# A change to a kernel

A Trainium2 kernel in raw Bass. Each change is traced through the code before it is run; then its result is given, and at the end why.

## The inputs

From the reference program:

~~~python
kernel_name = 'mk_xattn_ffn_d2_seqx_r2_39b8f1'
~~~

The reference program's inputs, by name, type and shape:

~~~text
x: float32 [4, 2048, 512]
ctx_1024: float32 [4, 128, 512]
mask_Bx1xSxS2_bf0: bool [4, 1, 2048, 128]
L0_xattn_Wq: float32 [512, 512]
L0_xattn_bq: float32 [512]
L0_xattn_Wk: float32 [512, 512]
L0_xattn_bk: float32 [512]
L0_xattn_Wv: float32 [512, 512]
L0_xattn_bv: float32 [512]
L0_xattn_Wo: float32 [512, 512]
L0_xattn_bo: float32 [512]
L0_xattn_temperature: float32 [16, 1, 1]
L0_ffn_w1: float32 [2048, 512]
L0_ffn_b1: float32 [2048]
L0_ffn_w2: float32 [512, 2048]
L0_ffn_b2: float32 [512]
L1_xattn_wq_w: float32 [512, 512]
L1_xattn_wq_b: float32 [512]
L1_xattn_wk_w: float32 [512, 512]
L1_xattn_wk_b: float32 [512]
L1_xattn_wv_w: float32 [512, 512]
L1_xattn_wv_b: float32 [512]
L1_xattn_wo_w: float32 [512, 512]
L1_xattn_wo_b: float32 [512]
L1_xattn_ln_g: float32 [512]
L1_xattn_ln_b: float32 [512]
L1_ffn_weight: float32 [512, 512]
L1_ffn_aux_weight1: float32 [512, 512]
L1_ffn_aux_weight2: float32 [512, 512]
L1_ffn_bias: float32 [512]
~~~

## The kernel

This version passes the check below. Parts that the changes do not touch are left out, as marked.

~~~python
import itertools
from contextlib import ExitStack
from typing import NamedTuple
import numpy as np
import concourse.bass as bass
from concourse import mybir
F32, F32R, BF16, U8 = mybir.dt.float32, mybir.dt.float32r, mybir.dt.bfloat16, mybir.dt.uint8
ALU = mybir.AluOpType
ACT = mybir.ActivationFunctionType
AX = mybir.AxisListType.X
RMAX = bass.bass_isa.ReduceOp.max
P = 128
NB, SEQ, D, KEYS = 4, 2048, 512, 128
# ... lines 14 to 16 left out
KC = D // P
FC = F // P
TPG = 4
GPB = SEQ // (TPG * P)
TPB = TPG * GPB
# ... lines 22 to 26 left out
MAGIC = 12582912.0
def f32(ap):
    return ap.bitcast(F32)
# ... lines 30 to 32 left out
    def wait_ge(self, e, i):
        if not isinstance(i, int) or i >= 0:
            e.wait_ge(self.sem, (i + 1) * self.unit)
def row(ap, i):
# ... lines 37 to 39 left out
    return ap[bass.ds(i, 1)].rearrange(f"z a {' '.join(names)} -> (z a) {' '.join(names)}")
def three(e, out, a, b, first, last):
    (ah, al), (bh, bl) = a, b
    e.matmul(out, ah, bh, start=first, stop=False)
    e.matmul(out, ah, bl, start=False, stop=False)
    return e.matmul(out, al, bh, start=False, stop=last)
def cut(i):
    return slice(i * P, i * P + P)
def prepare(nc, A, scr, ident, identb):
    with ExitStack() as ctx:
        def sb(name, shape, dt=F32):
            return ctx.enter_context(nc.sbuf_tensor("p_" + name, shape, dt))
        def ev(name, unit=1):
            return Event(scr["sem"]("p_" + name), unit)
        bank = [ctx.enter_context(nc.psum_tensor(f"p_bank{i}", [P, 512], F32)) for i in range(6)]
        bankb = [ctx.enter_context(nc.psum_tensor(f"p_bankb{i}", [P, 1024], BF16)) for i in range(2)]
        raw = [scr["xb"][1], sb("raw", [P, KC, D]), scr["xb"][0]]
        slot = [scr["wo"], scr["wq"], [sb(f"slot{h}", [P, KC, D], F32R) for h in "hl"]]
        ctxT = [sb(f"ctxT{h}", [P, KC, NB * KEYS], F32R) for h in "hl"]
        t1 = ctxT
        k1 = [sb(f"k1{h}", [P, NB, D], F32R) for h in "hl"]
        v1 = [sb(f"v1{h}", [P, NB, D], F32R) for h in "hl"]
        stage = [sb(f"stage{i}", [P, D]) for i in range(4)]
        outs = [[sb(f"outs{i}{h}", [P, D], F32R) for h in "hl"] for i in range(4)]
        bd = [[[sb(f"bd{i}{c}{h}", [P, P], F32R) for h in "hl"] for c in range(KC)] for i in range(2)]
        bdf = [sb(f"bdf{i}", [P, P]) for i in range(KC)]
# ... lines 66 to 80 stand in the diff
            return A["L0_ffn_w1"][i * D:(i + 1) * D, :].rearrange("(j p) n -> p j n", p=P)
        def w2_rows(i):
# ... lines 83 to 118 stand in the diff
        e_centred, e_share, e_eye = ev("centred"), ev("share"), ev("eye")
        small = [(cols[:, 0, :], A["L0_xattn_bk"].rearrange("(c p) -> p c", p=P)),
# ... lines 121 to 136 stand in the diff
            def turn(q):
                which, i = divmod(q, 4)
                e_quant.wait_ge(e, q)
                e_identb.wait_ge(e, 0)
                for h in range(2):
                    e_turned.wait_ge(e, 2 * (q - 1) + h)
                    for m in (2 * h, 2 * h + 1):
                        for j in range(4):
                            part = qb[q % 3][:, m, cut(j)] if which else qb[q % 3][:, j, cut(m)]
# ... lines 146 to 153 stand in the diff
                e_stlo.wait_ge(e, 12 + b)
                for c in range(KC):
# ... lines 156 to 177 stand in the diff
                for c in range(KC):
                    e_bdl.wait_ge(e, KC * b + c)
# ... lines 180 to 211 stand in the diff
            def chunks():
                for q in range(KC):
                    for n, dst in ((0, ctxT), (1, slot[0])):
                        e_first[n][q].wait_ge(e, 0)
                        e.activation(dst[0][:, q, :], raw[n][:, q, :], ACT.Copy).then_inc(*e_chi)
            def weight(j, p_read):
                i = W_LOAD[j]
                if j == W_CENTRED:
                    e_centred.wait_ge(e, 0)
                else:
                    e_raw[i % ring].wait_ge(e, nth(i))
                e_prod.wait_ge(e, p_read)
                e.activation(slot[W_SLOT[j]][0][:], raw[i % ring][:], ACT.Copy).then_inc(*e_whi)
            def turned(q):
                which, i = divmod(q, 4)
                for h in range(2):
                    e_turn.wait_ge(e, 2 * q + h)
                    if which and h == 0:
                        e_wst[i % 2].wait_ge(e, i // 2 - 1)
                    ms = slice(2 * h, 2 * h + 2)
# ... lines 232 to 238 stand in the diff
                e_prod.wait_ge(e, p)
                e.activation(dst, bank[p % 6][:], ACT.Copy).then_inc(*e_half_hi)
            def blocks(b):
                for c in range(KC):
                    e_gone.wait_ge(e, by_dve[place["bd"][KC * b + c]])
# ... lines 244 to 273 stand in the diff
                else:
                    e_prod.wait_ge(e, place["mb"][b - 1])
                for c in range(KC):
# ... lines 277 to 283 stand in the diff
                    p = place["m"][KC * b + i]
                    e_prod.wait_ge(e, p)
                    if n < 4:
                        e_stlo.wait_ge(e, 12 + n)
                    else:
                        e_mout[n % 4].wait_ge(e, n // 4 - 1)
# ... lines 290 to 306 stand in the diff
        @block.vector
        def _(e):
            steps = [0]
            def chunks():
                for q in range(KC):
                    for n, dst in ((0, ctxT), (1, slot[0])):
                        e_chi.wait_ge(e, 2 * q + n)
                        e.tensor_tensor(dst[1][:, q, :], raw[n][:, q, :], f32(dst[0][:, q, :]), ALU.subtract).then_inc(*e_clo)
            def weight(j):
                i, dst = W_LOAD[j], slot[W_SLOT[j]]
                e_whi.wait_ge(e, j)
                e.tensor_tensor(dst[1][:], raw[i % ring][:], f32(dst[0][:]), ALU.subtract).then_inc(*e_wlo)
# ... lines 319 to 332 stand in the diff
                steps[0] += 1
            def quantise(q):
                which, i = divmod(q, 4)
                r, scale = raw[Q_LOAD[q] % ring], scr["sw2" if which else "sw1"]
                n, lo = (1, i) if which else (4, 4 * i)
                src = r[:].rearrange("p j n -> p (j n)") if which else r[:]
                inv = am[:, 1, lo:lo + n]
                e_raw[Q_LOAD[q] % ring].wait_ge(e, nth(Q_LOAD[q]))
                after(e.tensor_reduce(am[:, 0, lo:lo + n], src, AX, ALU.max, apply_absolute_value=True))
# ... lines 342 to 355 stand in the diff
                e_sthi.wait_ge(e, n - 4)
# ... lines 357 to 363 stand in the diff
                p = place[kind][i]
                e_half_hi.wait_ge(e, n)
                e.tensor_tensor(dst[1], bank[p % 6][:], f32(dst[0]), ALU.subtract).then_inc(*e_gone)
            def blocks(b):
# ... lines 368 to 379 stand in the diff
            e_zeroed.wait_ge(e, 0)
            for j in range(4):
# ... lines 382 to 436 stand in the diff
            for i in range(TPG):
                last = e.bn_stats(st[:, i, :], x0[:, i, :])
            last.then_inc(*e_bn)
# ... lines 440 to 442 left out
            last.then_inc(*e_mv)
            e_mv.wait_ge(e, 0)
            e.tensor_scalar(rs[:, 0:TPG], mv[:, :, 1], LN_EPS, None, ALU.add).then_inc(*e_var)
# ... lines 446 to 454 stand in the diff
            weight(9)
        @block.gpsimd
        def _(e):
            e.memset(ident[:], 0.0).then_inc(*e_zero)
            e_zero.wait_ge(e, 0)
            e.affine_select(out=ident[:], in_=ident[:], compare_op=ALU.not_equal, fill=1.0, base=0, pattern=[[-1, P]],
                            channel_multiplier=1).then_inc(*e_ident)
            e_ident.wait_ge(e, 0)
            e.tensor_copy(identb[:], ident[:]).then_inc(*e_identb)
# ... lines 464 to 469 stand in the diff
            for n in range(8):
                if n >= 4:
                    e_send[n % 4].wait_ge(e, 1)
                low(n, [x[:] for x in outs[n % 4]])
            for b in range(NB):
                low(8 + b, [x[:, b, :] for x in k1])
            for b in range(NB):
                low(12 + b, [x[:, b, :] for x in v1])
            for b in range(NB):
                for i in range(KC):
                    n = (KC + 1) * b + i
                    e_copied.wait_ge(e, KC * b + i)
                    e.tensor_tensor(stage[n % 4][:, cut(i)], stage[n % 4][:, cut(i)], ident[:], ALU.add).then_inc(*e_eye)
# ... lines 483 to 486 left out
        def _(e):
            def load(i):
                r = i % ring
                free = i - ring
                if free in W_LOAD:
                    e_wlo.wait_ge(e, W_LOAD.index(free))
                elif free in Q_LOAD:
                    e_quant.wait_ge(e, Q_LOAD.index(free))
                elif free >= 0:
# ... lines 496 to 502 stand in the diff
                    e.dma_start(scr["kt"][:, h, :, c, :].rearrange("b p n -> p b n"),
                                f32(outs[c][h][:]).rearrange("p (b n) -> p b n", b=NB)).then_inc(*e_send[c])
            def send_v(b):
                e_stlo.wait_ge(e, 4 + b)
                for h in range(2):
                    e.dma_start(scr["v"][b, h], f32(outs[b][h][:])).then_inc(*e_send[b])
            def send_m(b):
                for i in range(KC + 1):
# ... lines 511 to 513 left out
                    else:
                        e_gone.wait_ge(e, by_dve[place["mb"][b]])
                    e.dma_start(scr["m"][b, :, i, :], stage[n % 4][:]).then_inc(*e_mout[n % 4])
            def send_w2(i):
                u = i % 2
                e_turned.wait_ge(e, 2 * (4 + i) + 1)
                e.dma_start(scr["w2_dram"][:, :, cut(i)], wst[u][:].rearrange("p m (j n) -> p (m j) n", j=4)).then_inc(*e_wst[u])
            for q in range(KC):
# ... lines 522 to 554 stand in the diff
            for i in range(KC):
                e_gone.wait_ge(e, by_dve[place["wc"][i]])
                for h in range(2):
                    e.dma_start(scr["wc"][h, :, i, :], f32(outs[i][h][:])).then_inc(*e_send[i])
            for i in range(4):
                e_send[i].wait_ge(e, 5)
# ... lines 561 to 563 left out
            e_raw[20 % ring].wait_ge(e, nth(20))
            e_raw[21 % ring].wait_ge(e, nth(21))
def body_steps(e, fn, before, after, per=TPB):
    for kk in range(-before, per):
        fn(0, kk)
    with e.Fori(1, NB - 1) as b:
        for kk in range(per):
            fn(b, kk)
    for kk in range(per + after):
        fn(NB - 1, kk)
def there(b, off, per=TPB):
    return not isinstance(b, int) or 0 <= b * per + off < NB * per
def attend(nc, A, scr, ident):
    with ExitStack() as ctx:
        def sb(name, shape, dt=F32):
            return ctx.enter_context(nc.sbuf_tensor("a_" + name, shape, dt))
        def ev(name, unit=1):
            return Event(scr["sem"]("a_" + name), unit)
# ... lines 582 to 599 left out
        bq = sb("bq", [P, KC])
# ... lines 601 to 609 left out
        mvb = sb("mvb", [P, TPB, 2])
        mxb, rsb = sb("mxb", [P, TPB]), sb("rsb", [P, TPB])
        e_const, e_b = ev("const"), ev("bias", 16)
# ... lines 613 to 621 left out
        e_pv, e_vl, e_vs, e_chi, e_clo = ev("pv"), ev("vl"), ev("vs"), ev("chi"), ev("clo")
        e_o, e_xo, e_x1, e_bn1, e_st1 = ev("o"), ev("xbo"), ev("x1"), ev("bn1"), ev("stats1")
        e_mk = ev("mxkept")
        e_ve, e_half, e_v1, e_r1 = ev("var"), ev("half"), ev("var1"), ev("rstd1")
# ... lines 626 to 631 stand in the diff
            return idle_bank[kk + XT] if opening(b, kk) else x_bank
        def last_group(w):
            return isinstance(w, int) and w >= NT - 4
# ... lines 635 to 643 left out
        def _(e):
            def xt(b, kk):
                o = kk + XT
                if not there(b, o):
# ... lines 648 to 651 left out
                if there(b, kk + QUERY):
                    e_qlo.wait_ge(e, b * TPB + kk + QUERY)
                elif not opening(b, kk):
                    e_xlo.wait_ge(e, b * TPB + o - 1)
                bank = x_bank_of(b, kk)
                for t in range(TPG):
                    last = e.transpose(bank[:, t * P:t * P + P], xb[g % 2][:, t, k * P:k * P + P], ident[:])
                last.then_inc(*e_xt)
            def scores(b, kk, t):
                if not there(b, kk):
# ... lines 662 to 741 left out
        def _(e):
# ... lines 743 to 751 left out
            def exp(b, kk, t):
# ... lines 753 to 755 left out
                for j in range(4):
                    last = e.activation(pr[:, t, j, :], s_bank[t][:, j * P:j * P + P], ACT.Exp,
                                        bias=nmax[kk % 2][:, t, j:j + 1], accum_out=sums[kk % 2][:, t, j:j + 1])
# ... lines 759 to 806 left out
        def _(e):
# ... lines 808 to 814 left out
            def smax(b, kk, t):
# ... lines 816 to 818 left out
                e.tensor_reduce(nmax[kk % 2][:, t, :], s_bank[t][:].rearrange("p (j n) -> p j n", j=4),
                                           AX, ALU.max, negate=True).then_inc(*e_max)
            def rc(b, kk, t):
                if not there(b, kk):
# ... lines 823 to 825 left out
            def plo(b, kk, slot):
                o, t = tile(b, kk, slot)
                if not there(b, o):
                    return
                e_phi.wait_ge(e, 4 * (b * TPB + o) + t)
                at = slice(t * P, t * P + P)
                e.tensor_tensor(pT[1][:, :, at], pt_bank[t % 2][:].rearrange("p (j n) -> p j n", j=4),
                                           f32(pT[0][:, :, at]), ALU.subtract).then_inc(*e_plo)
            def qlo(b, kk):
                o = kk + QUERY
                if not there(b, o):
# ... lines 837 to 841 left out
                e.scalar_tensor_tensor(out=qT[o % 2][1][:], in0=x_bank[:], scalar=bq[:, c:c + 1],
                                                  in1=f32(qT[o % 2][0][:]), op0=ALU.add, op1=ALU.subtract).then_inc(*e_qlo)
            def vsum(b, kk):
                o = kk - VALUE
                if not there(b, o):
                    return
                u = b * TPB + o
                e_clo.wait_ge(e, u - 1)
                for i in range(2):
                    e_vl.wait_ge(e, 2 * u + i)
                    at = slice(64 * i, 64 * i + 64)
                    e.tensor_tensor(cs[at, :], v_bank[i][at, :], vl[at, :], ALU.add).then_inc(*e_vs)
            def x1(b, kk):
                o = kk - ADD
# ... lines 856 to 864 stand in the diff
                e.tensor_tensor_reduce(out=xr[o % 4][:], in0=out_bank(w)[:], in1=xr[o % 4][:], scale=1.0, scalar=-3.0e38,
                                       op0=ALU.add, op1=ALU.max, accum_out=mxb[:, o % TPB:o % TPB + 1]).then_inc(*e_x1)
            def x1_stats(b, kk):
                o = kk - ADD
                if not there(b, o):
# ... lines 870 to 873 left out
                e_bn1.wait_ge(e, w)
                e.memset(tick[:], 0.0)
                e.bn_aggr(mvb[:, o % TPB, :], st1[:]).then_inc(*e_st1)
# ... lines 877 to 888 stand in the diff
                    return
                g, G = o // 4, b * GPB + o // 4
                if isinstance(G, int) and G == 0:
# ... lines 892 to 901 left out
            def norm(b, kk):
                o = kk + NORM
                if o % 4 or not there(b, o):
# ... lines 905 to 909 left out
                for t in range(TPG):
                    last = e.tensor_scalar(xb[g % 2][:, t, :], xb[g % 2][:, t, :], mv[g % 2][:, t, 0:1],
                                           rs[g % 2][:, t:t + 1], ALU.subtract, ALU.mult)
                last.then_inc(*e_xn)
            def step(b, kk):
# ... lines 915 to 933 left out
                plo(b, kk, 2)
                smax(b, kk, 3)
# ... lines 936 to 942 stand in the diff
            e.memset(eps[:], LN_EPS).then_inc(*e_half)
            e_half.wait_ge(e, 0)
# ... lines 945 to 950 left out
            def prob(b, kk, t):
                if not there(b, kk):
# ... lines 953 to 955 left out
                e.tensor_tensor(p, p, rcp[kk % 2][:, t, :].unsqueeze(2).to_broadcast([P, 4, KEYS]), ALU.mult).then_inc(*e_pn)
            def xbo(b, kk):
                o = kk - WO
                if not there(b, o):
                    return
                e_xr[o % 4].wait_ge(e, b * (TPB // 4) + o // 4)
                e.tensor_tensor(xr[o % 4][:], xr[o % 4][:], bo[:], ALU.add).then_inc(*e_xo)
            def clo(b, kk):
                o = kk - VALUE
                if not there(b, o):
# ... lines 966 to 968 left out
                e.tensor_tensor(cT[g % 2][1][:, c, :], cs[:], f32(cT[g % 2][0][:, c, :]), ALU.subtract).then_inc(*e_clo)
            def rstd(b, kk):
                o = kk + LN_B
                if o % 4 or not there(b, o):
# ... lines 973 to 980 left out
            def rstd1(b, kk):
# ... lines 982 to 998 left out
        def _(e):
            def load(b, kk):
                o = kk + LOAD
                if o % 4 or not there(b, o):
                    return
                g, G = o // 4, b * GPB + o // 4
                if isinstance(G, int) and G < 2:
                    return
                e_xt.wait_ge(e, 4 * (G - 2) + 3)
                e.dma_start(xb[g % 2][:], row(x_g, G)).then_inc(*e_x[g % 2])
# ... lines 1009 to 1019 left out
            def vals(b, kk):
# ... lines 1021 to 1025 left out
                for h in range(2):
                    src = row(scr["v"], B)[h].rearrange("p (c j n) -> p c j n", c=KC, j=4)
                    for j in range(4):
                        at = 64 * (h ^ (j // 2)) + 32 * (j % 2)
# ... lines 1030 to 1055 left out
def rest(nc, A, scr, ident, identb, out):
    with ExitStack() as ctx:
        def sb(name, shape, dt=F32):
            return ctx.enter_context(nc.sbuf_tensor("f_" + name, shape, dt))
        def ev(name, unit=1):
            return Event(scr["sem"]("f_" + name), unit)
# ... lines 1062 to 1072 left out
        w1, w2, wc, rows, hm = (scr[n] for n in ("w1", "w2", "wch", "rows", "hmax"))
        hq = [w1[:].rearrange("p k (f n) -> p (k f) n", n=512),
              room[:, 0:8, :].bitcast(BF16).rearrange("p a (b n) -> p (a b) n", b=2)]
        xn2, xn3, V = ([room[:, i + j, :] for j in range(2)] for i in (8, 10, 12))
        square, row2 = room[:, 14, :], room[:, 15, :]
        RING, HR = 8, 4
# ... lines 1079 to 1083 left out
        ring = sb("ring", [P, RING, D])
        X = [ring[:, i, :] for i in range(RING)]
# ... lines 1086 to 1095 left out
        e_step, e_top, e_all, e_scale, e_bias = ev("step"), ev("top"), ev("all"), ev("scale"), ev("bias")
# ... lines 1097 to 1133 left out
        def _(e):
# ... lines 1135 to 1170 left out
            def turn(w, e_in, e_read, src, bank, e_done):
                if not 0 <= w < NT:
                    return
                e_in.wait_ge(e, w)
                e_read.wait_ge(e, w - 1)
                for k in range(KC):
                    last = e.transpose(bank[:, cut(k)], src[w % 2][:, cut(k)], ident[:])
                last.then_inc(*e_done)
# ... lines 1179 to 1219 left out
        def _(e):
            def relu(u):
# ... lines 1222 to 1225 left out
                for t in range(TPG):
                    at = slice(TPG * u + t, TPG * u + t + 1)
# ... lines 1228 to 1318 left out
        def _(e):
            steps = itertools.count()
            mean, rstd = scr["mean1"], scr["rstd1"]
            def after(ins):
                ins.then_inc(*e_step)
                e_step.wait_ge(e, next(steps))
            def quantise(u):
                if u >= NG:
                    return
                e_relu.wait_ge(e, u - 1)
                e_t.wait_ge(e, 2 * (u - 2) + 1)
                e.tensor_scalar(xn[u % 2][:], xb[u % 2][:], MAGIC, MAGIC, ALU.add, ALU.subtract).then_inc(*e_xn)
# ... lines 1331 to 1350 left out
            def rounded(n):
# ... lines 1352 to 1427 left out
            after(e.tensor_tensor(mx[:], scr["mx1"][:], mean[:], ALU.subtract))
# ... lines 1429 to 1436 left out
            e.scalar_tensor_tensor(out=scr["qb"][:], in0=mean[:], scalar=-1.0, in1=scr["qa"][:],
                                   op0=ALU.mult, op1=ALU.mult).then_inc(*e_scale)
# ... lines 1439 to 1501 left out
        def _(e):
# ... lines 1503 to 1531 left out
            def biased(w):
                if not 0 <= w < NT:
                    return
                e_xn2.wait_ge(e, w)
                e.tensor_tensor(X[w % RING], X[w % RING], rows[:, 1, :], ALU.add).then_inc(*e_xb)
# ... lines 1537 to 1552 left out
        def _(e):
# ... lines 1554 to 1561 left out
            def keep(u, s):
                if u == group(0) or 4 * (NG - 1 - u) + s in AT_HAND:
                    return
                e_mx.wait_ge(e, PAIRS * u + 2 * s + 1)
                e.dma_start(scr["hidden"][4 * u + s], hf[s][:]).then_inc(*e_keep[s])
# ... lines 1567 to 1582 left out
            def load(w):
                if not 0 <= w < NT:
                    return
                e_out[w % RING].wait_ge(e, w // RING - 1)
                if 4 <= w < 8:
                    e_hq.wait_ge(e, 1)
                e.dma_start(X[w % RING], scr["x1"][TPG * group(w // 4) + w % 4]).then_inc(*e_x[w % RING])
# ... lines 1590 to 1633 left out
def program(nc, A, out):
    def dram(name, shape, dt=F32):
        return nc.dram_tensor(name, shape, dt).ap()
    with ExitStack() as ctx:
        def sb(name, shape, dt=F32):
            return ctx.enter_context(nc.sbuf_tensor(name, shape, dt))
        scr = {"sem": lambda name: nc.alloc_semaphore(name=name)}
# ... lines 1641 to 1647 left out
        scr["mean1"], scr["rstd1"], scr["mx1"] = (sb(n, [P, NT]) for n in ("mean1", "rstd1", "mx1"))
        ident, identb = sb("ident", [P, P]), sb("identb", [P, P], BF16)
        scr["w1"] = sb("w1", [P, KC, F], BF16)
        with ExitStack() as early:
            for name in ("wq", "wo"):
                scr[name] = [early.enter_context(nc.sbuf_tensor(f"{name}{h}", [P, KC, D], F32R)) for h in "hl"]
            scr["xb"] = [early.enter_context(nc.sbuf_tensor(f"xb{i}", [P, TPG, D], F32)) for i in range(2)]
# ... lines 1655 to 1663 left out
        scr["rows"] = sb("rows", [P, 3, D])
# ... lines 1665 to 1689 left out
~~~

## The check

Each version is built for the chip and then run in the instruction-level simulator with its race detector on. The run must end, and the outputs must be finite and agree with the reference within bounds. A version can fail by a data race, a semaphore race, a deadlock, NaN or inf, wrong values, a read of memory that it has not written, or a refusal by the build. The simulator fills memory that was never written with NaN and refuses most reads of bytes that still belong to an earlier tile. The race detector takes semaphore waits and drains, with what follows from them, as order. Queue order serves between TensorE's matmuls and transposes, except in the row-tile case below; on another engine it does not order a compute instruction's write after an earlier compute instruction's read, whatever the distance. It also counts as data races, when nothing orders them, two engines on one PSUM bank and 32-partition quadrant, reads included; two matmuls from different row tiles of one tiling mode into one bank and quadrant; and two Pool instructions in which different Q7 cores both read or both write the same 16 partitions, the cores being counted from each operand's start partition. A wait on an engine's compute instruction covers its earlier compute instructions. Most reads of SBUF or PSUM bytes last written under another tensor's name are refused, padding included.

## Change 1, to the kernel above

~~~diff
--- before.py
+++ after.py
@@ -66,15 +66,14 @@
         diag = sb("diag", [P, P])
         cols = sb("cols", [P, 4, KC])
         bqrep = [sb(f"bqrep{h}", [P, KC, P], F32R) for h in "hl"]
-        bqf = sb("bqf", [P, KC, P])
+        dg = sb("dg", [P, KC, P])
         rows = sb("rows", [P, 3, D])
         qb = [sb(f"qb{i}", [P, 4, D], BF16) for i in range(3)]
         wst = [sb(f"wst{i}", [P, 4, D], BF16) for i in range(2)]
         am = sb("am", [P, 2, FC])
-        means, share = sb("means", [P, KC + 1]), sb("share", [P, 1])
+        means, share, whole = sb("means", [P, KC + 1]), sb("share", [P, 1]), sb("whole", [P, 1])
         ones = sb("ones", [P, P])
         st, mv, rs = sb("st", [P, TPG, 6]), sb("mv", [P, TPG, 2]), sb("rs", [P, 2 * TPG])
-        dg = bqf
         def plain(name):
             return A[name].rearrange("(c p) n -> p c n", p=P)
         def w1_rows(i):
@@ -83,36 +82,36 @@
             return A["L0_ffn_w2"][i * P:(i + 1) * P, :].rearrange("p (j n) -> p j n", j=4)
         x_rows = A["x"].rearrange("b (g p t) d -> (b g) p t d", p=P, t=TPG)
         ring = len(raw)
-        order = [plain("ctxT"), plain("WkT0"), plain("WvT0"), plain("WkT1"), w1_rows(0), plain("WvT1"), w1_rows(1),
-                 plain("WoT1"), plain("Wq1"), w1_rows(2), w1_rows(3), w2_rows(0), w2_rows(1), w2_rows(2), plain("A1T"),
-                 plain("A2"), w2_rows(3), plain("WT"), plain("WqT0"), plain("WoT0"), x_rows[0], x_rows[1]]
-        W_LOAD, W_SLOT = (2, 3, 5, 7, 8, 14, 15, 17, 18, 19), (1, 2, 0, 1, 2, 0, 1, 2, 1, 0)
-        W_CENTRED = W_LOAD.index(7)
-        Q_LOAD = (4, 6, 9, 10, 11, 12, 13, 16)
+        order = [plain("ctxT"), plain("WkT0"), plain("WvT0"), plain("WkT1"), plain("WvT1"), w1_rows(0), plain("WoT1"),
+                 plain("Wq1"), w1_rows(1), w1_rows(2), w1_rows(3), w2_rows(0), w2_rows(1), w2_rows(2), plain("A1T"),
+                 w2_rows(3), plain("A2"), plain("WT"), plain("WqT0"), plain("WoT0"), x_rows[0], x_rows[1]]
+        W_LOAD, W_SLOT = (2, 3, 4, 6, 7, 14, 16, 17, 18, 19), (1, 2, 0, 1, 2, 0, 1, 2, 1, 0)
+        W_CENTRED = W_LOAD.index(6)
+        Q_LOAD = (5, 8, 9, 10, 11, 12, 13, 15)
         def nth(i):
             return i // ring - (i % ring < 2)
-        kinds = ["K"] * KC + ["V"] * NB + ["k1"] * NB + ["v1"] * NB + ["bd"] * KC
+        kinds = ["K"] * KC + ["V"] * NB + ["k1"] * NB + ["v1"] * (NB - 1) + ["bd"] * KC + ["v1"]
         for b in range(NB):
             kinds += ["t1"] * KC + ["bd"] * KC * (b + 1 < NB) + ["m"] * KC + ["mb"]
-        kinds += ["t"] * KC + ["wc"] * 2 + ["row"] + ["wc"] * 2
+        kinds += ["t"] * KC + ["row"] + ["wc"] * KC
         place = {}
         for p, kind in enumerate(kinds):
             place.setdefault(kind, []).append(p)
         by_act = [sum(k == "m" for k in kinds[:p + 1]) - 1 for p in range(len(kinds))]
         by_dve = [sum(k != "m" for k in kinds[:p + 1]) - 1 for p in range(len(kinds))]
         e_first, e_raw = [[ev(f"first{i}{q}", 16) for q in range(KC)] for i in range(2)], [ev(f"raw{i}", 16) for i in range(ring)]
-        e_small, e_rows = ev("small", 16), ev("rows", 16)
+        e_small, e_rows, e_row3 = ev("small", 16), ev("rows", 16), ev("row3", 16)
         e_zero, e_ident, e_identb, e_ones, e_half, e_diag, e_zeroed = (
             ev(n) for n in ("zero", "ident", "identb", "ones", "half", "diag", "zeroed"))
         e_chi, e_clo, e_whi, e_wlo = ev("chunkhi"), ev("chunklo"), ev("weighthi"), ev("weightlo")
         e_rc, e_scale = ev("temprcp"), ev("tempscale")
-        e_bqf, e_bqh, e_bql = ev("bq"), ev("bqhi"), ev("bqlo")
+        e_bqh, e_bql = ev("bqhi"), ev("bqlo")
         e_prod, e_gone, e_copied = ev("product"), ev("bankread"), ev("bankcopied")
         e_sthi, e_stlo = ev("stagehi"), ev("stagelo")
         e_send = [ev(f"send{i}", 16) for i in range(4)]
         e_bdh, e_bdl = ev("bdhi"), ev("bdlo")
         e_half_hi = ev("halvehi")
-        e_step, e_quant = ev("quantstep"), ev("quantised")
+        e_step, e_round, e_quant, e_whole = ev("quantstep"), ev("rounded"), ev("quantised"), ev("whole")
         e_turn, e_turned = ev("turn"), ev("turned")
         e_wst, e_mout = [ev(f"w2out{i}", 16) for i in range(2)], [ev(f"mout{i}", 16) for i in range(4)]
         e_bn, e_mv, e_var, e_rstd, e_dg = ev("bn"), ev("mv"), ev("var"), ev("rstd"), ev("diagonal")
@@ -121,16 +120,17 @@
                  (cols[:, 1, :], A["temp"].rearrange("(c p) -> p c", p=P)),
                  (cols[:, 3, :], A["L1_xattn_wq_b"].rearrange("(c p) -> p c", p=P))]
         ROWS = ("L0_xattn_bv", "L1_xattn_wk_b", "L1_xattn_wv_b", "L1_xattn_wo_b")
-        TURNS, PARTS = ((1,), (2,), (3, 4), (5, 6)), ((1,), (2, 3), (4, 5), (6,))
+        PARTS, AHEAD, BEHIND = ((1, 2), (3, 4), (5, 6), (7,)), (0, 2, 4, 6), (1, 3, 5, None)
         block = ctx.enter_context(nc.Block())
         @block.tensor
         def _(e):
+            def free(p):
+                if p >= 6 and kinds[p - 6] == "m":
+                    e_copied.wait_ge(e, by_act[p - 6])
+                elif p >= 6:
+                    e_gone.wait_ge(e, by_dve[p - 6])
             def product(p, terms, n=D):
-                if p >= 6:
-                    if kinds[p - 6] == "m":
-                        e_copied.wait_ge(e, by_act[p - 6])
-                    else:
-                        e_gone.wait_ge(e, by_dve[p - 6])
+                free(p)
                 for i, (a, b) in enumerate(terms):
                     last = three(e, bank[p % 6][:, 0:n], a, b, i == 0, i == len(terms) - 1)
                 last.then_inc(*e_prod)
@@ -146,8 +146,8 @@
                             at = (m % 2) * D + j * P
                             last = e.transpose(bankb[h][:, at:at + P], part, identb[:])
                     last.then_inc(*e_turn)
-            def rows_of(kind, s):
-                for b in range(NB):
+            def rows_of(kind, s, bs=range(NB)):
+                for b in bs:
                     product(place[kind][b], [([x[:, q, cut(b)] for x in ctxT], [x[:, q, :] for x in slot[s]])
                                              for q in range(KC)])
             def blocks(b):
@@ -156,22 +156,21 @@
                     lo = min(c * P, D - 2 * P)
                     product(place["bd"][KC * b + c], [([x[:, b, cut(c)] for x in v1], [x[:, b, lo:lo + 2 * P] for x in k1])],
                             2 * P)
-            for c in range(KC):
-                p = place["K"][c]
-                for q in range(KC):
-                    if c == 0:
-                        e_clo.wait_ge(e, 2 * q + 1)
-                    last = three(e, bank[p % 6][:], [x[:, q, cut(c)] for x in slot[0]], [x[:, q, :] for x in ctxT],
+            for q in range(KC):
+                e_clo.wait_ge(e, 2 * q + 1)
+                for c in range(KC):
+                    last = three(e, bank[place["K"][c]][:], [x[:, q, cut(c)] for x in slot[0]], [x[:, q, :] for x in ctxT],
                                  q == 0, q == KC - 1)
-                last.then_inc(*e_prod)
+                    if q == KC - 1:
+                        last.then_inc(*e_prod)
             e_wlo.wait_ge(e, 0)
             rows_of("V", 1)
             e_wlo.wait_ge(e, 1)
             rows_of("k1", 2)
             e_wlo.wait_ge(e, 2)
-            rows_of("v1", 0)
+            rows_of("v1", 0, range(NB - 1))
             blocks(0)
-            turn(0)
+            rows_of("v1", 0, (NB - 1,))
             for b in range(NB):
                 if b == 0:
                     e_wlo.wait_ge(e, 3)
@@ -180,32 +179,33 @@
                     product(place["t1"][KC * b + c], [([x[:] for x in bd[b % 2][c]], [x[:, c, :] for x in slot[1]])])
                 if b + 1 < NB:
                     blocks(b + 1)
+                turn(AHEAD[b])
                 if b == 0:
                     e_wlo.wait_ge(e, 4)
-                    e_bql.wait_ge(e, 0)
                 e_gone.wait_ge(e, by_dve[place["t1"][KC * b + KC - 1]])
                 for i in range(KC):
                     product(place["m"][KC * b + i], [([x[:, c, cut(i)] for x in slot[2]], [x[:, c, :] for x in t1])
                                                      for c in range(KC)])
+                if b == 0:
+                    e_bql.wait_ge(e, 0)
                 product(place["mb"][b], [([x[:, c, :] for x in bqrep], [x[:, c, :] for x in t1]) for c in range(KC)])
-                for q in TURNS[b]:
-                    turn(q)
+                if b + 1 < NB:
+                    turn(BEHIND[b])
             e_wlo.wait_ge(e, 6)
             for i in range(KC):
                 product(place["t"][i], [([x[:, q, cut(i)] for x in slot[0]], [x[:, q, :] for x in slot[1]])
                                         for q in range(KC)])
+            turn(7)
+            p = place["row"][0]
+            e_ones.wait_ge(e, 0)
+            e_dg.wait_ge(e, 0)
+            free(p)
+            for c in range(KC):
+                last = e.matmul(bank[p % 6][:, cut(c)], ones[:], dg[:, c, :], start=True, stop=True)
+            last.then_inc(*e_prod)
             e_wlo.wait_ge(e, 7)
             e_gone.wait_ge(e, by_dve[place["t"][KC - 1]])
             for i in range(KC):
-                if i == 2:
-                    turn(7)
-                    p = place["row"][0]
-                    e_ones.wait_ge(e, 0)
-                    e_dg.wait_ge(e, 0)
-                    e_gone.wait_ge(e, by_dve[p - 6])
-                    for c in range(KC):
-                        last = e.matmul(bank[p % 6][:, cut(c)], ones[:], dg[:, c, :], start=True, stop=True)
-                    last.then_inc(*e_prod)
                 product(place["wc"][i], [([x[:, q, cut(i)] for x in slot[2]], [x[:, q, :] for x in t1]) for q in range(KC)])
         @block.scalar
         def _(e):
@@ -232,7 +232,7 @@
                     dst = wst[i % 2][:, ms, :] if which else scr["w1"][:, ms, i * D:(i + 1) * D]
                     e.activation(dst, bankb[h][:].rearrange("p (m n) -> p m n", m=2), ACT.Copy).then_inc(*e_turned)
             def staged(n, dst):
-                e_gone.wait_ge(e, n)
+                e_gone.wait_ge(e, by_dve[place[("K", "V", "k1", "v1")[n // 4]][n % 4]])
                 e.activation(dst, stage[n % 4][:], ACT.Copy).then_inc(*e_sthi)
             def halve(kind, n, dst):
                 p = place[kind][n]
@@ -244,30 +244,36 @@
                     if c == 0 and b >= 2:
                         e_prod.wait_ge(e, place["t1"][KC * (b - 1) - 1])
                     e.activation(bd[b % 2][c][0][:], bdf[c][:], ACT.Copy).then_inc(*e_bdh)
+            def quantised(q):
+                e_round.wait_ge(e, q)
+                e_turn.wait_ge(e, 2 * (q - 3) + 1)
+                e.activation(qb[q % 3][:], raw[Q_LOAD[q] % ring][:], ACT.Identity, bias=whole[:]).then_inc(*e_quant)
             chunks()
-            with nc.allow_non_contiguous_dma(reason="few small vectors"):
-                for o, i in small:
-                    e.dma_start(o, i).then_inc(*e_small)
             weight(0, -1)
+            weight(1, -1)
             for c in range(KC):
-                staged(c, outs[c % 4][0][:])
-            e_bqf.wait_ge(e, 0)
-            e.activation(bqrep[0][:], bqf[:], ACT.Copy).then_inc(*e_bqh)
-            weight(1, -1)
-            for b in range(NB):
+                staged(c, outs[c][0][:])
+            weight(2, place["K"][-1])
+            for b in range(2):
                 e_send[b].wait_ge(e, 1)
                 staged(4 + b, outs[b][0][:])
-            weight(2, place["K"][-1])
-            for b in range(NB):
+            e_whole.wait_ge(e, 0)
+            quantised(0)
+            for b in range(2, NB):
+                e_send[b].wait_ge(e, 1)
+                staged(4 + b, outs[b][0][:])
+            for b in range(2):
                 staged(8 + b, k1[0][:, b, :])
             weight(3, place["V"][-1])
-            for b in range(2):
-                staged(12 + b, v1[0][:, b, :])
+            for b in range(2, NB):
+                staged(8 + b, k1[0][:, b, :])
             weight(4, place["k1"][-1])
-            for b in range(2, NB):
+            for b in range(NB - 1):
                 staged(12 + b, v1[0][:, b, :])
             blocks(0)
-            turned(0)
+            staged(12 + NB - 1, v1[0][:, NB - 1, :])
+            e_small.wait_ge(e, len(small) - 1)
+            e.activation(bqrep[0][:], cols[:, 3, :].unsqueeze(2).to_broadcast([P, KC, P]), ACT.Copy).then_inc(*e_bqh)
             for b in range(NB):
                 if b == 0:
                     e_prod.wait_ge(e, place["v1"][-1])
@@ -277,7 +283,8 @@
                     halve("t1", KC * b + c, t1[0][:, c, :])
                 if b + 1 < NB:
                     blocks(b + 1)
-                else:
+                turned(AHEAD[b])
+                if b + 1 == NB:
                     weight(5, place["v1"][-1])
                 for i in range(KC):
                     n = (KC + 1) * b + i
@@ -290,17 +297,18 @@
                     if n == 0:
                         e_share.wait_ge(e, 0)
                     e.activation(stage[n % 4][:], bank[p % 6][:], ACT.Identity, bias=share[:]).then_inc(*e_copied)
-                if b + 1 == NB:
-                    weight(6, place["t1"][-1])
-                for q in TURNS[b]:
-                    turned(q)
+                    if i in (0, 2) and i // 2 < len(PARTS[b]):
+                        quantised(PARTS[b][i // 2])
+                    if i == 2 and b + 1 == NB:
+                        weight(6, place["t1"][-1])
+                if b + 1 < NB:
+                    turned(BEHIND[b])
             weight(7, place["mb"][-1])
             for i in range(KC):
                 halve("t", i, t1[0][:, i, :])
+            turned(7)
             weight(8, place["t"][-1])
             for i in range(KC):
-                if i == 2:
-                    turned(7)
                 e_send[i].wait_ge(e, 3)
                 halve("wc", i, outs[i][0][:])
             weight(9, place["t"][-1])
@@ -319,14 +327,17 @@
             def centre(i):
                 r = raw[i % ring]
                 e_raw[i % ring].wait_ge(e, nth(i))
-                e_rows.wait_ge(e, 3)
-                e.tensor_reduce(means[:, 0:KC], r[:], AX, ALU.add)
-                after(e.tensor_reduce(means[:, KC:KC + 1], rows[:, 0, :], AX, ALU.add))
-                after(e.tensor_scalar(means[:], means[:], -1.0 / D, None, ALU.mult))
-                e.tensor_scalar(rows[:, 0, :], rows[:, 0, :], means[:, KC:KC + 1], None, ALU.add)
+                after(e.tensor_reduce(means[:, 0:KC], r[:], AX, ALU.add))
+                after(e.tensor_scalar(means[:, 0:KC], means[:, 0:KC], -1.0 / D, None, ALU.mult))
                 for c in range(KC):
                     last = e.tensor_scalar(r[:, c, :], r[:, c, :], means[:, c:c + 1], None, ALU.add)
                 last.then_inc(*e_centred)
+            def centre_row():
+                e_row3.wait_ge(e, 0)
+                mean = means[:, KC:KC + 1]
+                after(e.tensor_reduce(mean, rows[:, 0, :], AX, ALU.add))
+                after(e.tensor_scalar(mean, mean, -1.0 / D, None, ALU.mult))
+                after(e.tensor_scalar(rows[:, 0, :], rows[:, 0, :], mean, None, ALU.add))
             def after(ins):
                 ins.then_inc(*e_step)
                 e_step.wait_ge(e, steps[0])
@@ -342,14 +353,11 @@
                 after(e.tensor_scalar(scale[:, lo:lo + n], am[:, 0, lo:lo + n], Q_EPS, 1.0 / 127.0, ALU.max, ALU.mult))
                 after(e.reciprocal(inv, scale[:, lo:lo + n]))
                 if which:
-                    after(e.tensor_scalar(r[:], r[:], inv, MAGIC, ALU.mult, ALU.add))
+                    e.tensor_scalar(r[:], r[:], inv, MAGIC, ALU.mult, ALU.add).then_inc(*e_round)
                 else:
-                    for j in range(3):
-                        e.tensor_scalar(r[:, j, :], r[:, j, :], am[:, 1, lo + j:lo + j + 1], MAGIC, ALU.mult, ALU.add)
-                    after(e.tensor_scalar(r[:, 3, :], r[:, 3, :], am[:, 1, lo + 3:lo + 4], MAGIC, ALU.mult, ALU.add))
-                after(e.tensor_scalar(r[:], r[:], MAGIC - 128.0, MAGIC + 127.0, ALU.max, ALU.min))
-                e_turn.wait_ge(e, 2 * (q - 3) + 1)
-                e.tensor_scalar(qb[q % 3][:], r[:], MAGIC, None, ALU.subtract).then_inc(*e_quant)
+                    for j in range(4):
+                        last = e.tensor_scalar(r[:, j, :], r[:, j, :], am[:, 1, lo + j:lo + j + 1], MAGIC, ALU.mult, ALU.add)
+                    last.then_inc(*e_round)
             def evacuated(kind, i, n, fn):
                 p = place[kind][i]
                 e_prod.wait_ge(e, p)
@@ -357,7 +365,7 @@
                 e_stlo.wait_ge(e, n - 4)
                 fn(stage[n % 4][:], bank[p % 6][:]).then_inc(*e_gone)
             def biased(kind, bias, n, bs=range(NB)):
-                e_rows.wait_ge(e, bias)
+                e_rows.wait_ge(e, 2)
                 for b in bs:
                     evacuated(kind, b, n + b, lambda o, i: e.tensor_tensor(o, i, rows[:, bias, :], ALU.add))
             def halve(kind, i, n, dst):
@@ -368,12 +376,13 @@
                 for c in range(KC):
                     p = place["bd"][KC * b + c]
                     at = c * P - min(c * P, D - 2 * P)
-                    dst = bd[b % 2][c]
                     e_prod.wait_ge(e, p)
                     e_diag.wait_ge(e, 0)
                     e_bdl.wait_ge(e, KC * (b - 1) + c)
                     e.scalar_tensor_tensor(out=bdf[c][:], in0=bank[p % 6][:, at:at + P], scalar=1.0 / DK, in1=diag[:],
                                            op0=ALU.mult, op1=ALU.mult).then_inc(*e_gone)
+                for c in range(KC):
+                    dst = bd[b % 2][c]
                     e_bdh.wait_ge(e, KC * b + c)
                     e.tensor_tensor(dst[1][:], bdf[c][:], f32(dst[0][:]), ALU.subtract).then_inc(*e_bdl)
             e.memset(diag[:], 0.0).then_inc(*e_zeroed)
@@ -382,55 +391,58 @@
                 last = e.memset(diag[32 * j:32 * j + 32, 32 * j:32 * j + 32], 1.0)
             last.then_inc(*e_diag)
             chunks()
+            weight(0)
+            weight(1)
             e_small.wait_ge(e, len(small) - 1)
             e.reciprocal(cols[:, 2, :], cols[:, 1, :]).then_inc(*e_rc)
             e_rc.wait_ge(e, 0)
             e.tensor_scalar(cols[:, 2, :], cols[:, 2, :], SCALE, None, ALU.mult).then_inc(*e_scale)
             e_scale.wait_ge(e, 0)
             for c in range(KC):
-                if c == 2:
-                    weight(0)
                 evacuated("K", c, c, lambda o, i, c=c: e.tensor_scalar(o, i, cols[:, 0, c:c + 1], cols[:, 2, c:c + 1],
                                                                        ALU.add, ALU.mult))
-            e.tensor_copy(bqf[:], cols[:, 3, :].unsqueeze(2).to_broadcast([P, KC, P])).then_inc(*e_bqf)
-            e_bqh.wait_ge(e, 0)
-            e.tensor_tensor(bqrep[1][:], bqf[:], f32(bqrep[0][:]), ALU.subtract).then_inc(*e_bql)
-            weight(1)
+            weight(2)
+            biased("V", 0, 4, (0, 1))
             quantise(0)
-            biased("V", 0, 4)
-            weight(2)
+            biased("V", 0, 4, (2, 3))
             biased("k1", 1, 8, (0, 1))
             centre(W_LOAD[W_CENTRED])
             biased("k1", 1, 8, (2, 3))
             weight(3)
             biased("v1", 2, 12, (0, 1))
             weight(4)
-            biased("v1", 2, 12, (2, 3))
+            biased("v1", 2, 12, (2,))
             blocks(0)
+            biased("v1", 2, 12, (3,))
             for b in range(NB):
                 for c in range(KC):
                     halve("t1", KC * b + c, KC * b + c, [x[:, c, :] for x in t1])
                 if b + 1 < NB:
                     blocks(b + 1)
-                else:
+                for i, q in enumerate(PARTS[b]):
+                    quantise(q)
+                    if b == 0 and i == 0:
+                        e_bqh.wait_ge(e, 0)
+                        e.tensor_tensor(bqrep[1][:], cols[:, 3, :].unsqueeze(2).to_broadcast([P, KC, P]), f32(bqrep[0][:]),
+                                        ALU.subtract).then_inc(*e_bql)
+                        centre_row()
+                if b + 1 == NB:
                     weight(5)
-                for q in PARTS[b]:
-                    quantise(q)
-                if b + 1 == NB:
+                    e_ident.wait_ge(e, 0)
+                    for c in range(KC):
+                        last = e.tensor_scalar(dg[:, c, :], ident[:], scr["sw2"][:, c:c + 1], None, ALU.mult)
+                    last.then_inc(*e_dg)
                     weight(6)
                 n, p = (KC + 1) * b + KC, place["mb"][b]
                 e_prod.wait_ge(e, p)
                 e_mout[n % 4].wait_ge(e, n // 4 - 1)
-                e_centred.wait_ge(e, 0)
                 e.tensor_tensor(stage[n % 4][:], bank[p % 6][:], rows[:, 0, :], ALU.add).then_inc(*e_gone)
             weight(7)
             for i in range(KC):
                 halve("t", i, 16 + i, [x[:, i, :] for x in t1])
-            quantise(7)
-            e_ident.wait_ge(e, 0)
-            for c in range(KC):
-                last = e.tensor_scalar(dg[:, c, :], ident[:], scr["sw2"][:, c:c + 1], None, ALU.mult)
-            last.then_inc(*e_dg)
+            p = place["row"][0]
+            e_prod.wait_ge(e, p)
+            e.tensor_copy(scr["sw2row"][:], bank[p % 6][:]).then_inc(*e_gone)
             weight(8)
             x0 = raw[20 % ring]
             e_raw[20 % ring].wait_ge(e, nth(20))
@@ -446,9 +458,6 @@
             for i in range(KC):
                 halve("wc", i, 20 + i, [x[:] for x in outs[i]])
                 if i == 1:
-                    p = place["row"][0]
-                    e_prod.wait_ge(e, p)
-                    e.tensor_copy(scr["sw2row"][:], bank[p % 6][:]).then_inc(*e_gone)
                     e_rstd.wait_ge(e, 0)
                     for t in range(TPG):
                         e.tensor_scalar(x0[:, t, :], x0[:, t, :], mv[:, t, 0:1], rs[:, t:t + 1], ALU.subtract, ALU.mult)
@@ -464,6 +473,7 @@
             e.memset(ones[:], 1.0).then_inc(*e_ones)
             e.memset(rs[:, TPG:2 * TPG], -0.5).then_inc(*e_half)
             e.memset(share[:], -1.0 / D).then_inc(*e_share)
+            e.memset(whole[:], -MAGIC).then_inc(*e_whole)
             def low(n, dst):
                 e_sthi.wait_ge(e, n)
                 e.tensor_tensor(dst[1], stage[n % 4][:], f32(dst[0]), ALU.subtract).then_inc(*e_stlo)
@@ -496,7 +506,7 @@
                     e_clo.wait_ge(e, 2 * (KC - 1) + free)
                 e.dma_start(raw[r][:], order[i]).then_inc(*e_raw[r])
             def bias_row(i):
-                e.dma_start(rows[:, i % 3, :], A[ROWS[i]].rearrange("(a n) -> a n", a=1).to_broadcast([P, D])).then_inc(*e_rows)
+                e.dma_start(rows[:, i % 3, :], A[ROWS[i]].rearrange("(a n) -> a n", a=1).to_broadcast([P, D])).then_inc(*(e_rows if i < 3 else e_row3))
             def send_k(c):
                 e_stlo.wait_ge(e, c)
                 for h in range(2):
@@ -522,33 +532,40 @@
                 for i in range(2):
                     e.dma_start(raw[i][:, q, :], order[i][:, q, :]).then_inc(*e_first[i][q])
             load(2)
+            with nc.allow_non_contiguous_dma(reason="few small vectors"):
+                for o, i in small:
+                    e.dma_start(o, i).then_inc(*e_small)
             load(3)
+            load(4)
             for i in range(3):
                 bias_row(i)
-            load(4)
             load(5)
+            load(6)
             for c in range(KC):
                 send_k(c)
-            load(6)
             load(7)
-            for b in range(NB):
-                send_v(b)
+            send_v(0)
+            send_v(1)
+            load(8)
+            send_v(2)
+            send_v(3)
             bias_row(3)
-            for i in (8, 9, 10, 11):
-                load(i)
+            load(9)
+            load(10)
             send_m(0)
+            load(11)
             load(12)
             send_m(1)
             load(13)
             load(14)
+            send_w2(0)
             send_m(2)
             load(15)
-            send_w2(0)
             load(16)
+            send_w2(1)
             load(17)
+            send_w2(2)
             send_m(3)
-            send_w2(1)
-            send_w2(2)
             for i in (18, 19, 20, 21):
                 load(i)
             send_w2(3)
@@ -626,6 +643,7 @@
         x_g = A["x"].rearrange("b (g p t) d -> (b g) p t d", p=P, t=TPG)
         LOAD, LN_A, LN_B, NORM, XT, QUERY = 10, 8, 7, 6, 5, 1
         VALUE, WO, ADD, STORE = 1, 5, 6, 7
+        HALF = TPB // 2
         def opening(b, kk):
             return isinstance(b, int) and b == 0 and kk + XT < 4
         def x_bank_of(b, kk):
@@ -856,9 +874,10 @@
                 if not there(b, o):
                     return
                 w = b * TPB + o
-                if o % TPB == 0 and there(b, o - 1):
-                    keep(b, o - TPB)
-                    e_mk.wait_ge(e, b + o // TPB - 1)
+                if o % HALF == 0 and there(b, o - TPB):
+                    e_mk.wait_ge(e, b * 2 + o // HALF - 2)
+                if o % HALF == 2 and there(b, o - 2 - HALF):
+                    keep(b, o - 2 - HALF)
                 e_o.wait_ge(e, w)
                 e_xo.wait_ge(e, w)
                 e.memset(tick[:], 0.0)
@@ -877,12 +896,12 @@
                 e_st1.wait_ge(e, w)
                 e.tensor_scalar(rsb[:, o % TPB:o % TPB + 1], mvb[:, o % TPB, 1:2], LN_EPS, None, ALU.add).then_inc(*e_v1)
             def keep(b, off):
-                at = b * TPB + off
-                e_st1.wait_ge(e, at + TPB - 1)
-                e.tensor_copy(scr["mean1"][:, bass.ds(at, TPB)], mvb[:, :, 0])
-                e_r1.wait_ge(e, at + TPB - 1)
-                e.tensor_copy(scr["rstd1"][:, bass.ds(at, TPB)], rsb[:])
-                e.tensor_copy(scr["mx1"][:, bass.ds(at, TPB)], mxb[:]).then_inc(*e_mk)
+                at, s = b * TPB + off, slice(off % TPB, off % TPB + HALF)
+                e_st1.wait_ge(e, at + HALF - 1)
+                e.tensor_copy(scr["mean1"][:, bass.ds(at, HALF)], mvb[:, s, 0])
+                e_r1.wait_ge(e, at + HALF - 1)
+                e.tensor_copy(scr["rstd1"][:, bass.ds(at, HALF)], rsb[:, s])
+                e.tensor_copy(scr["mx1"][:, bass.ds(at, HALF)], mxb[:, s]).then_inc(*e_mk)
             def stats(b, kk, ahead, tiles, group):
                 o = kk + ahead
                 if o % 4 or not there(b, o):
@@ -936,7 +955,7 @@
                 plo(b, kk, 3)
                 x1_stats(b, kk)
             body_steps(e, step, LOAD, STORE)
-            keep(NB - 1, 0)
+            keep(NB - 1, HALF)
         @block.gpsimd
         def _(e):
             e.memset(half[:], -0.5)
~~~

### Trace

1. Inventory, in diff order.
 - `bqf` goes and `dg` becomes its own [P,KC,P] tensor of the same size. `whole` [P,1] is new.
 - `order`, `W_LOAD`, `Q_LOAD` are permuted. `kinds` moves v1[3] behind bd(0) and `row` before `wc`. Semaphores `e_row3`, `e_round`, `e_whole` are added; `e_bqf` goes.
 - PE: `free`, q-outer K loop, new turn places, row product after t.
 - ACT: `quantised`, new staging order, `bqrep` hi from `cols`.
 - DVE: `centre_row` is split off, the clamp and final subtract leave `quantise`, `blocks` becomes two loops, and parts are reordered.
 - Pool: memset of `whole`. SP: `small` DMAs and a new load/send order.
 - attend: `keep` works on halves of 8 tiles, with new `e_mk` indices.

2. Product numbers: K 0-3, V 4-7, k1 8-11, v1 12-14, bd 15-18, v1[3] 19. For b=0: t1 20-23, bd 24-27, m 28-31, mb 32. b=1 starts at 33, b=2 at 46, b=3 at 59; t 68-71, row 72, wc 73-76. `by_dve` is right only if DVE evacuates in this order. DVE runs K, V(0,1), V(2,3), k1, v1(0,1), v1(2), `blocks(0)`, v1(3), then per b t1, bd, mb, then t, row, wc. It matches. `staged` no longer uses n but `by_dve[place[...]]`, so n=15 waits for product 19, index 19.

3. K loop: four accumulation groups are open together, but in banks 0-3, one each. `first_mm` clears only its own bank, so none disturbs another. `last.then_inc` fires at q=3 in c order, and each q waits `e_clo` 2q+1, which covers both tensors' chunks.

4. Ring loads: load(i) waits for the reader of i-3. Load 5 waits `e_wlo` 0, 6 wlo 1, 7 wlo 2, 8 quant 0, 9 wlo 3, 10 wlo 4, 11 to 16 quant 1 to 6, 17 wlo 5, 18 quant 7, 19 wlo 6. Does `e_quant` still cover every raw access? DVE rounds in place, incrementing `e_round`; ACT waits `e_round.wait_ge(e, q)`, reads raw and increments `e_quant`. Both engines are covered. Load 20 is in raw[2], which is xb[0], with nth(20)=6, its seventh load.

5. `quantised`: `qb[q%3]` is overwritten after `e_turn` 2(q-3)+1. For q=3 that is turn(0), issued by PE in b=0; for q=7 it is turn(4), ahead of m in b=2. The input is x·inv+MAGIC, and adding -MAGIC is exact. Does dropping the clamp change values? `scale` is max|x|/127, so the ratio exceeds 127 by rounding only and still rounds to 127. `whole` is memset by Pool and waited through `e_whole`.

6. Startup deadlock check. ACT runs weights 0 and 1, then staged K. DVE does both lows before K evacuation, needing loads 2 and 3 and `e_small`, all early on SP. ACT's staged(4) needs send_k, behind load(6), which needs wlo 1: already done. quantise(0) needs load 5. send_v(0,1) need stlo 4 and 5, then load(8) needs quant 0, which ACT runs before staged(6). DVE's V(2,3) follows quantise(0) but does not wait for quant. No cycle.

7. k1/v1: weight(3) waits `e_centred`; DVE centres after k1(0,1), and ACT has staged 8 and 9. DVE's k1(2) wants sthi 6, already done. blocks(0) on PE wants stlo 12; ACT stages 12 after weight(4), whose load 7 waits wlo 2. v1[3] on bank 1 waits for product 13. ACT then waits for v1[-1]=19 before overwriting ctxT as t1.

8. b=0: PE issues t1, bd(1), turn(0), m, then `e_bql`. DVE makes bql after quantise(1) (load 8), without needing ACT's m copies; `e_bqh` precedes the loop. `centre_row` needs `bias_row(3)`, behind send_v(3), whose stlo 7 follows V[3]'s read of `rows[:,0]`, so the overwrite is ordered too. mb(0), n=4, wants mout[0] 0: send_m(0) is behind load(10), wlo 4. Fine.

9. b=2: mb, n=14, wants mout[2] 2, sent by send_m(2), which sits behind `send_w2(0)`, needing turned index 9. turned(4) is AHEAD[2], before m on ACT; PE issues turn(4) before m. b=3: send_m(3) sits behind send_w2(2), index 13: turned(6), AHEAD[3], which itself wants wst[0] index 0 from send_w2(0). quantise(7) wants load 15, right after send_m(2). DVE's weight(6) before mb(3) wants `e_whi` 6, given by ACT at i=2, dependent on load 16 (quant 6) only. This closes.

10. Tail: `free(72)` looks at product 66, an m, so it waits `e_copied` 15. `dg` is written by DVE after quantise(7), `after` having ordered sw2, and `e_dg` gates PE. The four row matmuls are single shots on disjoint columns of bank 0, so clearing bits loses nothing. The copy's `e_gone` comes between t and wc, as numbered.

11. `blocks` halves: `bdf[c]` is rewritten after `e_bdl` KC(b-1)+c, which follows DVE's read and, through `e_bdh`, ACT's. Dropping `e_bqf` leaves bqrep reading `cols`, with both ACT and DVE waiting for `e_small` 2. `e_rows.wait_ge(e, 2)` asks the full count of three DMAs. `am` columns reused by q=4 lie behind many `after` waits.

12. `keep`, HALF=8. Body o runs -6..9. -6%8=2, so at b=1, o=-6 (w=10) `keep(1,-16)` stores tiles 0-7; o=2 (w=18) stores 8-15. For b=3, o=-6, 2 and 10 store 32-39, 40-47, 48-55, and the last `keep(3,8)` stores 56-63. None is missed or doubled. At w=16 the wait is index 2+0-2=0; at w=24, index 1; at w=32, index 2, whose keep ran at w=26. Its `e_st1` wait covers the earlier mxb writes, and `e_r1` asks a tile three steps back. rstd1's body on Pool is left out.

13. Every new access found has a closing wait. The riskiest is ACT's read of raw in `quantised` beside the ring reload, closed by `e_quant.wait_ge(e, Q_LOAD.index(free))`. Left-out parts and the cross-engine ordering are the remaining risk. The forecast is a pass.

Verdict before the run: it passes the check (chance of passing: 86 in 100).

### Result

The version passed the check. It also gave the right result on a Trainium2 chip.

## Why change 1 passed

A near version failed with a data race:

~~~text
PsumBankConflict: PSUM bank conflict (core 0): PE WRITE(p_bank0) and the earlier Activation READ(p_bank0) both use PSUM bank 0, partitions 0-31, and nothing orders them: the earlier instruction is Activation instruction #102 and engine PE is only synchronized with Activation instructions through #101.
Prior Instruction I-1192 : ACT Activation wait:S[p_mout2]>=64 out=[dt.float32@p_stage2_set:[[512, 128], [1, 512]]] in=[dt.float32@p_bank0_set:[[512, 128], [1, 512]], dt.float32@p_share_set:[[1, 128], [1, 1]], 1, 0] func=ActivationFunctionType.Identity  update:S[p_bankcopied]++1
[cut]
~~~

From that version to this one:

~~~diff
--- before.py
+++ after.py
@@ -125,10 +125,11 @@
         @block.tensor
         def _(e):
+            def free(p):
+                if p >= 6 and kinds[p - 6] == "m":
+                    e_copied.wait_ge(e, by_act[p - 6])
+                elif p >= 6:
+                    e_gone.wait_ge(e, by_dve[p - 6])
             def product(p, terms, n=D):
-                if p >= 6:
-                    if kinds[p - 6] == "m":
-                        e_copied.wait_ge(e, by_act[p - 6])
-                    else:
-                        e_gone.wait_ge(e, by_dve[p - 6])
+                free(p)
                 for i, (a, b) in enumerate(terms):
                     last = three(e, bank[p % 6][:, 0:n], a, b, i == 0, i == len(terms) - 1)
@@ -199,5 +200,5 @@
             e_ones.wait_ge(e, 0)
             e_dg.wait_ge(e, 0)
-            e_gone.wait_ge(e, by_dve[p - 6])
+            free(p)
             for c in range(KC):
                 last = e.matmul(bank[p % 6][:, cut(c)], ones[:], dg[:, c, :], start=True, stop=True)
~~~

The place most easily broken is the row product's new slot. Placed before `wc`, it is product 72 in bank 0, whose previous user is product 66, the last `m`. ACT, not DVE, empties that bank and increments `e_copied`. `free(p)` sees `kinds[66] == "m"` and waits for `by_act[66]`, index 15.

The near version wrote `e_gone.wait_ge(e, by_dve[p - 6])`. `by_dve[66]` is 50, DVE's read of product 62, which says nothing about ACT's copy. The message fits: for m[15], n = 18, so the output is `stage[2]`, the wait is `p_mout2` at (3+1)·16 = 64, and the bank is 66 % 6 = 0. PE was ordered only through Activation #101, likely `weight(6)`, covered by the `e_wlo` 6 wait; #102 is that copy.

The same `e_gone` line stood in the kernel before the change. There the row was the third product after `t`, number 74, and its predecessor 68 was a `t` product, which ACT reads first and DVE last, behind `e_half_hi`.

The rule comes from the message, and the Trainium skill's PSUM page agrees: two engines on one bank and quadrant need an order, reads included. What the near version does on a chip is not run.

The trace in hindsight. The forecast was right. Step 10 decided it: product 72 follows product 66, an `m`, so `e_copied` 15; the recount agrees, and the near version's conflict confirms that wait was needed. Step 13 named the read of `raw` riskiest instead.

Step 9 is false in "dependent on load 16 (quant 6) only": `weight(6, place["t1"][-1])` also waits for product 62, and ACT reaches it after three `m` copies with their `e_prod` and `e_mout` waits. The `e_mout` waits are met by send_m(2) and the `e_prod` waits by PE, whose `m` products do not wait for `weight(6)`, so the step's end stands.

Step 12 left `rstd1` on Pool unseen. The pass settles the doubts over dropped clamping, left-out parts and ordering for this check, and the chip run gave the right result.

To carry over. When a product moves within a bank rotation whose banks are emptied by different engines, recompute which product used its bank before and check that the waits ahead of the new one cover every engine's read of that one, as `e_copied` 15 does here for ACT's copy.
